# A change to a kernel

A Trainium2 kernel in Tile for eight cores. Each change is traced through the code before it is run; then its result is given, and at the end why.

## The inputs

From the reference program:

~~~python
kernel_name = 'mk_flamingo_gated_d1_seqx_r4_a84ed0'
~~~

The reference program's inputs, by name, type and shape, before any split over the cores:

~~~text
x: bfloat16 [1, 2048, 256]
ctx_768: bfloat16 [1, 1601, 192]
g_xattn: bfloat16 [1]
g_ffn: bfloat16 [1]
L0_xattn_Wq: bfloat16 [256, 256]
L0_xattn_bq: bfloat16 [256]
L0_xattn_Wk: bfloat16 [192, 256]
L0_xattn_bk: bfloat16 [256]
L0_xattn_Wv: bfloat16 [192, 256]
L0_xattn_bv: bfloat16 [256]
L0_xattn_W1: bfloat16 [256, 512]
L0_xattn_b1: bfloat16 [512]
L0_xattn_W2: bfloat16 [512, 256]
L0_xattn_b2: bfloat16 [256]
L0_ffn_Wg: bfloat16 [256, 16]
L0_ffn_bg: bfloat16 [16]
L0_ffn_w1: bfloat16 [16, 256, 256]
L0_ffn_b1: bfloat16 [16, 1]
L0_ffn_w2: bfloat16 [16, 256, 256]
L0_ffn_b2: bfloat16 [16, 1]
L0_ffn_w3: bfloat16 [16, 256, 256]
L0_ffn_b3: bfloat16 [16, 1]
~~~

## The kernel

This version passes the check below. Parts that the changes do not touch are left out, as marked.

~~~python
import concourse.tile as tile
from concourse import bass
from concourse import mybir
from concourse.kernels.custom_comms.mesh import tile_mesh_allgather_device
F32 = mybir.dt.float32
BF16 = mybir.dt.bfloat16
I32 = mybir.dt.int32
ALU = mybir.AluOpType
ACT = mybir.ActivationFunctionType
AX = mybir.AxisListType
GROUPS = [list(range(8))]
NTOK = 256
# ... lines 13 to 22 left out
class CountingPE:
    def __init__(self, pe):
        self.pe, self.cols = pe, 0.0
    def matmul(self, out, lhsT, rhs, **kw):
# ... lines 27 to 29 left out
        self.cols += n * lhsT.shape[0] / 128
        return self.pe.matmul(out, lhsT=lhsT, rhs=rhs, **kw)
    def transpose(self, out, in_, ident):
        self.cols += in_.shape[0] * in_.shape[0] / 128
# ... lines 34 to 36 left out
def robust(tc, nc, ins, out, P, Q):
    V, S, G, T = nc.vector, nc.scalar, nc.gpsimd, nc.tensor
    C = 64
    with (
        tc.sbuf_pool(name="r_const", bufs=1) as cp,
        tc.sbuf_pool(name="r_work", bufs=1) as wp,
        tc.sbuf_pool(name="r_rot", bufs=3) as rp,
        tc.psum_pool(name="r_ps", bufs=2) as pp,
    ):
# ... lines 46 to 48 left out
        ctx = ins["ctx_768"][0]
        nc.scalar.dma_start(out=ctx_sb[:, 0:4, :], in_=ctx[0:512].rearrange("(k p) d -> p k d", p=128))
# ... lines 51 to 58 left out
        nc.sync.dma_start(out=ctx_sb[:, 4:12, :], in_=ctx[512:1536].rearrange("(k p) d -> p k d", p=128))
        nc.sync.dma_start(out=ctx_sb[0:65, 12, :], in_=ctx[1536:1601])
# ... lines 61 to 103 left out
        G.affine_select(out=idf[:], in_=idf[:], compare_op=ALU.not_equal, fill=1.0, base=0,
# ... lines 105 to 121 left out
        G.affine_select(out=smask[:], in_=smask[:], compare_op=ALU.is_ge, fill=0.0, base=0,
                        pattern=[[-16, 8], [0, 8]], channel_multiplier=1)
        G.affine_select(out=smask[:], in_=smask[:], compare_op=ALU.is_ge, fill=0.0, base=15,
# ... lines 125 to 167 left out
        tp = pp.tile([128, 2, 256], BF16, tag="r_sm", name="r_tpq")
# ... lines 169 to 173 left out
        qp = pp.tile([128, 2, 256], F32, tag="r_sm", name="r_qp")
# ... lines 175 to 187 left out
        for c in range(4):
            k0, k1 = 4 * c, min(4 * c + 4, KT)
            n = min(NKEY, k1 * 128) - k0 * 128
            tA = pp.tile([128, 2, 512], BF16, tag="r_sm", name="r_tA")
# ... lines 192 to 198 left out
            for j in range(2):
                kp = pp.tile([128, 512], F32, tag="r_sm", name="r_kp")
# ... lines 201 to 205 left out
            for k in range(k0, k1):
                kn = min(128, NKEY - k * 128)
                vp = pp.tile([128, 256], F32, tag="r_sm", name="r_vp")
# ... lines 209 to 217 left out
        for t in range(2):
            for h in range(NH):
                j, a, b = h // 8, h % 8 // 2, h % 2
                for c in range(4):
                    n = min(512, NKEY - 512 * c)
                    mp = pp.tile([128, 512], F32, tag="r_sm", name="r_mp")
# ... lines 224 to 239 left out
        def scores(us):
            sc = pp.tile([128, 3, 512], F32, tag="r_big", name="r_sc")
# ... lines 242 to 253 left out
        def pv(us, pt):
            for i, (j, k, a) in enumerate(us):
                kn = min(128, NKEY - k * 128)
                if j not in accs:
                    accs[j] = pp.tile([128, 2, 256], F32, tag="r_sm", name="r_acc")
# ... lines 259 to 264 left out
        def normalize(j):
            sm = wp.tile([128, 2, 256], F32, name=f"sums{j}")
            V.stream_shuffle(out=sm[:], in_=accs[j][:], mask=shuf)
            V.reciprocal(sm[:], sm[:])
            V.tensor_tensor(out=aT[:, 2 * j : 2 * j + 2, :], in0=accs[j][:], in1=sm[:], op=ALU.mult)
# ... lines 270 to 280 left out
        hp = pp.tile([128, 4, 256], F32, tag="r_big", name="r_hp")
# ... lines 282 to 288 left out
        yp = pp.tile([128, 2, 256], F32, tag="r_sm", name="r_yp")
# ... lines 290 to 304 left out
        tpf = pp.tile([128, 2, 256], F32, tag="r_sm", name="r_tpf")
# ... lines 306 to 309 left out
        lp = pp.tile([128, 256], F32, tag="r_sm", name="r_lp")
# ... lines 311 to 359 left out
        np_ = pp.tile([128, 8], F32, tag="r_sm", name="r_np_")
# ... lines 361 to 374 left out
        slot = wp.tile([128, 256], F32, name="r_slot")
        V.tensor_tensor(out=slot[:], in0=cum[:], in1=msk[:], op=ALU.mult)
        tps = pp.tile([128, 2, 2, 16], F32, tag="r_sm", name="r_tps")
# ... lines 378 to 396 left out
        vps = pp.tile([128, 8, 2], F32, tag="r_sm", name="r_vps")
# ... lines 398 to 404 left out
        for c in range(2):
            cs = slice(512 * c, 512 * c + 512)
            gp = pp.tile([128, 2, 512], F32, tag="r_big", name="r_gp")
# ... lines 408 to 413 left out
            src = xs
            for l, dst in ((0, h1), (1, h2)):
                lp_ = pp.tile([128, 2, 512], F32, tag="r_big", name="r_lp_")
                for m in range(2):
                    T.matmul(lp_[:, m, :], lhsT=ones[:], rhs=ebr[:, l, 8 * c : 8 * c + 8, :].rearrange("p e s -> p (e s)"),
                             start=True, stop=False, skip_group_check=True)
                for e in range(8):
                    for m in range(2):
                        for k in range(2):
                            T.matmul(lp_[:, m, 64 * e : 64 * e + 64],
                                     lhsT=we[l][:, 8 * c + e, k, m * 128 : m * 128 + 128],
                                     rhs=src[:, k, 512 * c + 64 * e : 512 * c + 64 * e + 64],
                                     start=False, stop=(k == 1), skip_group_check=True)
                S.activation(dst[:, :, cs], lp_[:], ACT.Relu)
                src = dst
            y3 = pp.tile([128, 4, 256], F32, tag="r_big", name="r_y3")
            for e in range(8):
                for k in range(2):
                    T.matmul(y3[64 * (e % 2) : 64 * (e % 2) + 64, e // 2, :],
                             lhsT=h2[:, k, 512 * c + 64 * e : 512 * c + 64 * e + 64],
                             rhs=we[2][:, 8 * c + e, k, :], start=(k == 0), stop=(k == 1), skip_group_check=True)
            for i in range(4):
                I = 4 * c + i
                V.tensor_scalar(out=yS[:, I, :], in0=y3[:, i, :], scalar1=b3c[:, I : I + 1], scalar2=vs[:, I : I + 1],
                                op0=ALU.add, op1=ALU.mult)
            stp = pp.tile([128, 4, 256], BF16, tag="r_sm", name="r_stp")
            for i in range(4):
                for t in range(2):
                    T.transpose(stp[:, i, t * 128 : t * 128 + 128],
                                Sb[:, t, 8 * c + 2 * i : 8 * c + 2 * i + 2, :].rearrange("p e s -> p (e s)"), idb[:])
            S.copy(ST[:, 4 * c : 4 * c + 4, :], stp[:])
        op = pp.tile([128, 2, 256], F32, tag="r_sm", name="r_op")
        res = wp.tile([128, 2, 256], BF16, name="r_res")
        for t in range(2):
            for i in range(8):
                T.matmul(op[:, t, :], lhsT=ST[:, i, t * 128 : t * 128 + 128], rhs=yS[:, i, :],
                         start=(i == 0), stop=(i == 7), skip_group_check=True)
            V.scalar_tensor_tensor(out=res[:, t, :], in0=op[:, t, :], scalar=tg[:, 1:2], in1=x1[:, t, :],
                                   op0=ALU.mult, op1=ALU.add)
        every = wp.tile([128, 8, 512], BF16, name="r_every")
        tile_mesh_allgather_device(tc, every[:], res[:].rearrange("p t d -> p (t d)"), "R p f -> S p R f", replica_groups=GROUPS)
        nc.sync.dma_start(out=out[0].rearrange("(r t p) d -> p r t d", r=8, p=128),
                          in_=every[:].rearrange("p r (t d) -> p r t d", t=2))
def kernel(tc, ins, outs):
    nc = tc.nc
    out = outs[0]
    ins = {k: v[tuple(slice(None) for _ in v.shape)] for k, v in ins.items()}
    P = "L0_xattn_"
    Q = "L0_ffn_"
    with tc.sbuf_pool(name="flag", bufs=1) as fp:
        flag = fp.tile([1, 1], I32, name="flag")
        fast(tc, nc, ins, out, P, Q, flag)
        rv = nc.values_load(flag[0:1, 0:1], min_val=0, max_val=1)
        with tc.If(rv > 0):
            robust(tc, nc, ins, out, P, Q)
def fast(tc, nc, ins, out, P, Q, flag):
    V, S, G, T = nc.vector, nc.scalar, nc.gpsimd, CountingPE(nc.tensor)
    S.preload_act_table_set("natural_log_exp_and_others")
    KT, NKEY = 5, 4 * 128 + 65
    with (
        tc.sbuf_pool(name="const", bufs=1) as cp,
        tc.sbuf_pool(name="work", bufs=1) as wp,
        tc.sbuf_pool(name="rot", bufs=3) as rp,
        tc.manual_schedule(),
    ):
        x_sb = wp.tile([128, 2, 256], BF16, name="x_sb")
        ctx_sb = wp.tile([128, KT, 192], BF16, name="ctx_sb")
        ctx = ins["ctx_768"][0]
        wk = wp.tile([96, 2, 256], BF16, name="wk")
        wv = wp.tile([96, 2, 256], BF16, name="wv")
        wq = wp.tile([128, 2, 256], BF16, name="wq")
        bqr = wp.tile([128, 256], BF16, name="bqr")
        V.memset(bqr[:], 0.0)
        def load_ctx(eng, k0, k1):
            eng.dma_start(out=ctx_sb[:, k0:k1, :], in_=ctx[128 * k0 : 128 * k1].rearrange("(k p) d -> p k d", p=128))
        nc.sync.dma_start(out=x_sb[:], in_=ins["x"][0].rearrange("(t p) d -> p t d", p=128))
        load_ctx(S, 0, 2)
        nc.sync.dma_start(out=wk[:], in_=ins[P + "Wk"].rearrange("(k p) d -> p k d", p=96))
        S.dma_start(out=wq[:], in_=ins[P + "Wq"].rearrange("(k p) d -> p k d", p=128))
        nc.sync.dma_start(out=bqr[0:1], in_=ins[P + "bq"].unsqueeze(0))
# ... lines 494 to 506 stand in the diff
        V.memset(onb[:], 1.0)
        epsc = cp.tile([128, 1], F32, name="epsc")
        V.memset(epsc[:], EPS)
        ctT = wp.tile([96, 2, KT * 128], BF16, name="ctT")
        vA = wp.tile([128, KT, NH, 17], BF16, name="vA")
        G.memset(vA[:, :, :, 16:17], 1.0)
        kvs = wp.tile([128, 256 + 272], BF16, name="kvs")
        kvr = wp.tile([128, 8, 256 + 272], BF16, name="kvr")
        G.memset(kvs[:, 256:528].rearrange("p (h d) -> p h d", d=17)[:, :, 16:17], 1.0)
        par_i = cp.tile([128, 2], I32, name="par_i")
        par = cp.tile([128, 2], F32, name="par")
        gx_b = wp.tile([128, 2], BF16, name="gx_b")
        nc.sync.dma_start(out=gx_b[:, 0:1], in_=ins["g_xattn"].partition_broadcast(128))
        nc.sync.dma_start(out=gx_b[:, 1:2], in_=ins["g_ffn"].partition_broadcast(128))
        w1f = wp.tile([128, 2, 512], BF16, name="w1f")
        nc.sync.dma_start(out=w1f[:], in_=ins[P + "W1"].rearrange("(k p) d -> p k d", p=128))
        bvc = wp.tile([128, 2], BF16, name="bvc")
        nc.sync.dma_start(out=bvc[:], in_=ins[P + "bv"].rearrange("(k p) -> p k", p=128))
        b1r = wp.tile([1, 512], BF16, name="b1r")
        nc.sync.dma_start(out=b1r[:], in_=ins[P + "b1"].unsqueeze(0))
        w2f = wp.tile([128, 4, 256], BF16, name="w2f")
        nc.sync.dma_start(out=w2f[:], in_=ins[P + "W2"].rearrange("(k p) d -> p k d", p=128))
        b2r = wp.tile([1, 256], BF16, name="b2r")
        nc.sync.dma_start(out=b2r[:], in_=ins[P + "b2"].unsqueeze(0))
        wg_b = wp.tile([128, 2, 16], BF16, name="wg_b")
        nc.sync.dma_start(out=wg_b[:], in_=ins[Q + "Wg"].rearrange("(k p) e -> p k e", p=128))
        eb = wp.tile([1, 2, 16], BF16, name="eb")
        nc.sync.dma_start(out=eb[:, 0, :], in_=ins[Q + "b1"].rearrange("e o -> o e"))
        nc.sync.dma_start(out=eb[:, 1, :], in_=ins[Q + "b2"].rearrange("e o -> o e"))
        eb3 = wp.tile([128, 16], BF16, name="eb3")
        nc.sync.dma_start(out=eb3[:], in_=ins[Q + "b3"].rearrange("e o -> (e o)").partition_broadcast(128))
        we = [wp.tile([128, NE, 2, 256], BF16, name="e" + n) for n in ("w1", "w2", "w3")]
        idf = cp.tile([128, 128], F32, name="idf")
        G.tensor_copy(idf[:], idb[:])
        tri = cp.tile([128, 128], BF16, name="tri")
        G.affine_select(out=tri[:], in_=onb[:, 0:128], compare_op=ALU.is_ge, fill=0.0, base=0,
                        pattern=[[1, 128]], channel_multiplier=-1)
        def blockmask(name, n, w):
            t = cp.tile([128, n], F32, name=name)
            G.memset(t[:], 1.0)
            G.affine_select(out=t[:], in_=t[:], compare_op=ALU.is_ge, fill=0.0, base=0,
                            pattern=[[-w, n]], channel_multiplier=1)
            G.affine_select(out=t[:], in_=t[:], compare_op=ALU.is_ge, fill=0.0, base=w - 1,
                            pattern=[[w, n]], channel_multiplier=-1)
            return t
        smask = blockmask("smask", 8, 16)
        vm = blockmask("vm", 4, 32)
        blk = cp.tile([128, 2, 16], BF16, name="blk")
        G.memset(blk[:], 0.0)
        for j in range(2):
            G.tensor_copy(blk[:, j, 8 * j : 8 * j + 8], smask[:])
        iot = cp.tile([128, 25], F32, name="iot")
        G.iota(iot[:], pattern=[[1, 25]], base=0, channel_multiplier=0, allow_small_or_imprecise_dtypes=True)
        io1 = cp.tile([128, C], BF16, name="io1")
        G.iota(io1[:], pattern=[[1, C]], base=1, channel_multiplier=0, allow_small_or_imprecise_dtypes=True)
        send = wp.tile([128, 28], F32, name="send")
        G.memset(send[:], 0.0)
        G.memset(send[:, 0:1], 3.0e38)
        esum = cp.tile([128, 16], BF16, name="esum")
        tg = cp.tile([128, 2], F32, name="tg")
        ge = cp.tile([128, 2], F32, name="ge")
        b1g = cp.tile([128, 512], BF16, name="b1g")
        b2g = cp.tile([128, 256], BF16, name="b2g")
        G.memset(b1g[:], 0.0)
        G.memset(b2g[:], 0.0)
        w2g = cp.tile([128, 4, 256], BF16, name="w2g")
        b3c = cp.tile([128, 4], F32, name="b3c")
        b3t = cp.tile([128, 4, 4], F32, name="b3t")
        ebr = cp.tile([128, 2, 2, 8, C], BF16, name="ebr")
        G.memset(ebr[:], 0.0)
        wg = cp.tile([128, 2, 16], F32, name="wg")
        wgc = cp.tile([128, 2, 16], F32, name="wgc")
        xnT = wp.tile([128, 2, 2, 128], BF16, name="xnT")
        qbd = wp.tile([128, 2, 2, 2, 128], BF16, name="qbd")
        kT = wp.tile([128, 2, KT * 128], BF16, name="kT")
        x1 = wp.tile([128, 2, 256], F32, name="x1")
        xb = wp.tile([128, 2, 256], BF16, name="xb")
        lgr = wp.tile([128, 2, 8, 16], F32, name="lgr")
        lgt = lgr[:, :, 0, :]
        lg = wp.tile([128, 2, 24 + 128], F32, name="lg")
# ... lines 587 to 606 left out
        with tc.psum_pool(name="ps", bufs=2) as pp:
            def sm(shape, dt, name):
                return pp.tile(shape, dt, tag="sm", name=name, bufs=1)
            def big(shape, dt, name):
                return pp.tile(shape, dt, tag="sc", name=name, bufs=3)
            class QHalf:
# ... lines 613 to 620 left out
                def trans(self):
                    tp = sm([128, 2, 128], BF16, "tpq")
# ... lines 623 to 625 left out
                def proj(self, j):
                    t = self.t
                    js = slice(j * 128, j * 128 + 128)
                    qp = sm([128, 128], F32, "qp")
                    T.matmul(qp[:], lhsT=bqr[:, js], rhs=onb[:, 0:128], start=True, stop=False)
                    for d in range(2):
                        T.matmul(qp[:], lhsT=wq[:, d, js], rhs=xnT[:, d, t, :], start=False, stop=(d == 1))
                    V.tensor_tensor(out=qbd[:, t, j], in0=qp[:].unsqueeze(1).to_broadcast([128, 2, 128]),
                                    in1=par[:].unsqueeze(2).to_broadcast([128, 2, 128]), op=ALU.mult)
            def warm(dst, n, start=True):
                w = dst.shape[-1]
                while n >= 64:
                    c = int(min(w, n))
                    T.matmul(dst[:, 0:c], lhsT=onb[:, 0:128], rhs=onb[:, 0:c], start=start, stop=True,
                             skip_group_check=True)
                    n -= c
            class KV:
# ... lines 643 to 646 left out
                def trans(self, part=None, act=False):
# ... lines 648 to 650 left out
                    if part != 1:
                        if act:
                            self.tA = big([96, 2, 512], BF16, "tA0")
                        else:
                            self.tA = sm([96, 2, 512], BF16, "tA")
# ... lines 656 to 667 left out
                def key(self, j, act=False, kp=None):
                    kp = sm([128, 512], F32, "kp") if kp is None else kp
                    for d in range(2):
                        T.matmul(kp[:, 0 : self.n], lhsT=wk[:, d, j * 128 : j * 128 + 128], rhs=ctT[:, d, self.cs],
                                 start=(d == 0), stop=(d == 1))
                    if act:
                        S.copy(kT[:, j, self.cs], kp[:, 0 : self.n])
                    else:
                        V.tensor_copy(kT[:, j, self.cs], kp[:, 0 : self.n])
            def val(*ks):
                kn = min(128, NKEY - ks[-1] * 128)
                vp = sm([128, 2, 256], F32, "vp")
                for i, k in enumerate(ks):
                    for d in range(2):
                        T.matmul(vp[0:kn, i, :], lhsT=ctT[:, d, k * 128 : k * 128 + kn], rhs=wv[:, d, :],
                                 start=(d == 0), stop=(d == 1), skip_group_check=True)
                V.tensor_copy(vA[0:kn, ks[0] : ks[-1] + 1, :, 0:16],
                              vp[0:kn, 0 : len(ks)].rearrange("p i (h d) -> p i h d", d=16))
            ownT = wp.tile([96, 2, 128], BF16, name="ownT")
            def own_trans():
                tA = sm([96, 2, 128], BF16, "tAo")
                for d in range(2):
                    T.transpose(tA[:, d, :], ctx_own[:, 96 * d : 96 * d + 96], idb[:])
                V.tensor_copy(ownT[:], tA[:])
            def own_key():
                kp = sm([128, 2, 128], F32, "kpo")
# ... lines 694 to 698 left out
            def own_val():
                vp = sm([128, 256], F32, "vpo")
# ... lines 701 to 705 left out
            def own_send():
# ... lines 707 to 734 left out
            spare = {}
            avq = []
            def scores(n, hf, us):
                sc = big([128, 2, 4, 128], F32, "sc")
                kn = 65 if us[0][0] == 6 else 128
                for h in range(2):
                    for i, (kp, j, a) in enumerate(us):
                        k, jj = (2 * kp + h, j) if kp < 6 else (12, h)
                        T.matmul(sc[0:kn, i, 2 * h : 2 * h + 2, :],
                                 lhsT=key_of(k, jj, a),
                                 rhs=qbd[32 * a : 32 * a + 32, hf, jj], start=True, stop=True, skip_group_check=True)
                pt = rp.tile([128, 2, 4, 128], BF16, name="pt", bufs=8)
                S.activation(pt[0:kn, 0 : len(us)], sc[0:kn, 0 : len(us)], ACT.Exp, scale=0.25)
                avq.append((hf, us, pt, kn))
            def av():
                hf, us, pt, kn = avq.pop(0)
                first = False
                for i, (kp, j, a) in enumerate(us):
                    for h in range(2):
                        k, jj = (2 * kp + h, j) if kp < 6 else (12, h)
                        if hf not in accs:
                            full = pp.tile([128, 512], F32, tag="acc", name="acc", bufs=1)
                            accs[hf] = full[:, 0 : NH * 17].rearrange("p (h d) -> p h d", d=17)
                            spare[hf] = full[:, NH * 17 : 512]
                            first = True
                        for b in range(2):
                            hd = 8 * jj + 2 * a + b
                            T.matmul(accs[hf][:, hd, :], lhsT=pt[0:kn, i, 2 * h + b, :], rhs=val_of(k, kn, hd),
                                     start=first, stop=False, skip_group_check=True)
                            first = False
            class Tail:
# ... lines 766 to 769 left out
                    self.at = rp.tile([128, NH, 16], BF16, name="at")
# ... lines 771 to 773 left out
                def norm(self):
                    acc = accs[self.t]
                    V.reciprocal(self.rcp[:], acc[:, :, 16:17])
                    V.tensor_tensor(out=self.at[:], in0=acc[:, :, 0:16], in1=self.rcp[:].to_broadcast([128, NH, 16]),
                                    op=ALU.mult)
                def trans(self):
                    ap_ = sm([128, 2, 128], BF16, "ap_")
# ... lines 781 to 783 left out
                def hidden(self, h, act, hp=None):
                    hp = sm([128, 2, 128], F32, "hp") if hp is None else hp.rearrange("p (i k) -> p i k", i=2)
# ... lines 786 to 797 left out
                def out_tok(self, part):
                    t = self.t
                    if part == 0 and t == 0:
                        self.yp = sm([128, 256], F32, "yp")
# ... lines 802 to 811 left out
                def out_dim_x(self):
                    for d in range(2):
                        ds = slice(d * 128, d * 128 + 128)
                        T.matmul(self.yT[:, d, :], lhsT=x_sb[:, self.t, ds], rhs=idb[:], start=(d == 0), stop=False,
                                 skip_group_check=True)
                        T.matmul(self.yT[:, d, :], lhsT=b2g[:, ds], rhs=onb[:, 0:128], start=False, stop=False,
                                 skip_group_check=True)
                def out_dim(self, d, act):
                    t = self.t
                    if d == 0 and t == 0:
                        self.yT = sm([128, 2, 128], F32, "yT")
                        self.out_dim_x()
                    yT = self.yT
                    ds = slice(d * 128, d * 128 + 128)
                    for m in range(4):
                        T.matmul(yT[:, d, :], lhsT=w2g[:, m, ds], rhs=self.hT[:, m, :], start=False, stop=(m == 3),
# ... lines 828 to 835 left out
                def logits(self):
                    lp = sm([128, 16], F32, "lp")
# ... lines 838 to 841 left out
                def spread(self):
                    lr = sm([128, 128], F32, "lr")
# ... lines 844 to 862 left out
                S.activation(ge[:], ge[:], ACT.Exp)
            def gate_c():
                V.tensor_scalar(out=ge[:], in0=ge[:], scalar1=1.0, scalar2=None, op0=ALU.add)
                V.reciprocal(ge[:], ge[:])
                V.tensor_scalar(out=tg[:], in0=ge[:], scalar1=-2.0, scalar2=1.0, op0=ALU.mult, op1=ALU.add)
                V.tensor_scalar(out=b2g[0:1], in0=b2r[:], scalar1=tg[0:1, 0:1], scalar2=None, op0=ALU.mult)
            def setup_w2():
                V.tensor_scalar(out=w2g[:], in0=w2f[:], scalar1=tg[:, 0:1], scalar2=None, op0=ALU.mult)
            def setup_b1():
                bp = sm([1, 512], F32, "bp")
                for d in range(2):
                    T.matmul(bp[:], lhsT=bvc[:, d : d + 1], rhs=w1f[:, d, :], start=(d == 0), stop=(d == 1))
                V.tensor_tensor(out=b1g[0:1], in0=bp[:], in1=b1r[:], op=ALU.add)
            def setup_wg():
                V.tensor_copy(wg[:], wg_b[:])
                wgm = sm([128, 16], F32, "wgm")
                for d in range(2):
                    T.matmul(wgm[:], lhsT=onb[:, 0:128], rhs=wg_b[:, d, :], start=(d == 0), stop=(d == 1))
                V.scalar_tensor_tensor(out=wgc[:], in0=wgm[:].unsqueeze(1).to_broadcast([128, 2, 16]),
                                       scalar=-1.0 / 256, in1=wg[:], op0=ALU.mult, op1=ALU.add)
            def setup_small():
                with nc.allow_low_precision("0 and 1"):
                    V.tensor_reduce(out=esum[:], in_=idb[:].rearrange("p (s e) -> p e s", e=16), axis=AX.X, op=ALU.add)
                V.tensor_tensor(out=b3t[:], in0=eb3[:].rearrange("p (i e) -> p i e", e=4),
                                in1=vm[:].unsqueeze(1).to_broadcast([128, 4, 4]), op=ALU.mult)
                V.tensor_reduce(out=b3c[:], in_=b3t[:], axis=AX.X, op=ALU.add)
                for h in range(2):
                    for l in range(2):
                        hh = h if l == 0 else 1 - h
                        V.tensor_copy(ebr[0:1, h, l], eb[:, l, 8 * hh : 8 * hh + 8].unsqueeze(2).to_broadcast([1, 8, C]))
            sqk = wp.tile([128, 2, KT * 128], BF16, name="sqk")
            sqo = wp.tile([128, 256], BF16, name="sqo")
            sqq = wp.tile([128, 2, 2, 2, 128], BF16, name="sqq")
            nkq = wp.tile([128, 2, 16], F32, name="nkq")
            def squares():
                G.memset(sqk[:, :, NKEY:], 0.0)
                for j in range(2):
                    G.tensor_tensor(out=sqk[:, j, 0:NKEY], in0=kT[:, j, 0:NKEY], in1=kT[:, j, 0:NKEY], op=ALU.mult)
                G.tensor_tensor(out=sqo[:], in0=kvs[:, 0:256], in1=kvs[:, 0:256], op=ALU.mult)
                G.tensor_tensor(out=sqq[:], in0=qbd[:], in1=qbd[:], op=ALU.mult)
            def norm_k():
                np_ = sm([128, KT + 1, 16], F32, "nkp")
                for i in range(KT + 1):
                    for j in range(2):
                        sq = sqk[:, j, 128 * i : 128 * i + 128] if i < KT else sqo[:, 128 * j : 128 * j + 128]
                        T.matmul(np_[:, i, :], lhsT=sq, rhs=blk[:, j, :], start=(j == 0), stop=(j == 1),
                                 skip_group_check=True)
                V.tensor_reduce(out=nkq[:, 0, :], in_=np_[:].rearrange("p i e -> p e i"), axis=AX.X, op=ALU.max)
            def norm_q():
                np_ = sm([128, 2, 16], F32, "nqp")
                for t in range(2):
                    for i in range(4):
                        T.matmul(np_[:, t, :], lhsT=sqq[:, t, i // 2, i % 2, :], rhs=blk[:, i // 2, :],
                                 start=(i == 0), stop=(i == 3), skip_group_check=True)
                V.tensor_reduce(out=nkq[:, 1, :], in_=np_[:].rearrange("p t e -> p e t"), axis=AX.X, op=ALU.max)
            def norm_send():
                np_ = sm([16, 2, 128], F32, "nkT")
                for i in range(2):
                    T.transpose(np_[:, i, :], nkq[:, i, :], idf[:])
                V.tensor_reduce(out=send[0:16, 26:28], in_=np_[:], axis=AX.X, op=ALU.max)
            q0, q1 = QHalf(0), QHalf(1)
            kv = [KV(c) for c in range(2)]
            q0.stats()
            V.tensor_scalar(out=par_i[:, 1:2], in0=pi[:], scalar1=4, scalar2=1,
                            op0=ALU.logical_shift_right, op1=ALU.bitwise_and)
            V.tensor_copy(par[:, 1:2], par_i[:, 1:2])
            V.tensor_scalar(out=par[:, 0:1], in0=par[:, 1:2], scalar1=-1.0, scalar2=1.0, op0=ALU.mult, op1=ALU.add)
            wm0 = big([128, 2, 512], F32, "wm0")
            warm(wm0[:, 0, :], 2560)
            q0.ln.rstd()
            q0.apply()
            kv[0].trans(act=True)
            warm(wm0[:, 0, 0:128], 256)
            q0.trans()
            warm(wm0[:, 0, 0:128], 256)
            kv[0].key(0, act=True, kp=wm0[:, 1, :])
            q0.proj(0)
            full = [(kp, j, a) for kp in range(6) for j in range(2) for a in range(4)]
            short = [(6, 0, a) for a in range(4)]
            seq = []
# ... lines 943 to 951 stand in the diff
                22: [setup_small], 23: [norm_k], 24: [norm_q], 25: [norm_send],
            }
            bg1 = {
                2: [t0.norm], 4: [t0.trans], 6: [lambda: t0.hidden(0, False)],
                8: [lambda: t0.hidden(1, False)], 10: [lambda: t0.out_tok(0)], 11: [lambda: t0.out_tok(1)],
                12: [t0.keep], 13: [lambda: t0.out_dim(0, False)], 14: [lambda: t0.out_dim(1, False)],
                15: [t0.ln.rstd_a], 16: [t0.ln.rstd_b], 17: [t0.logits],
# ... lines 959 to 964 stand in the diff
                scores(n, hf, us)
                local = n if hf == 0 else n - n0
                if hf == 0:
                    lag = 6 if n < 8 else 5 if n < 10 else 4 if n < 12 else 3
                else:
                    lag = 3 if local < 23 else 2 if local < 25 else 1
                while len(avq) > lag:
# ... lines 972 to 984 stand in the diff
            wmt = big([128, 2, 512], F32, "wmt")
            yy = big([128, 2, 512], F32, "yy")
            zz = big([128, 2, 512], F32, "zz")
            t1.yp = yy[:, 0, 0:256]
            t1.norm()
            t1.out_tok_x()
            warm(wmt[:, 0, :], 768)
            t1.trans()
            t1.yT = pp.tile([128, 2, 128], F32, tag="acc", name="yT1", bufs=1)
            t1.out_dim_x()
            warm(wmt[:, 0, :], 256)
            t1.hidden(0, False, zz[:, 0, 0:256])
            t1.hidden(1, True, zz[:, 1, 0:256])
            warm(wmt[:, 0, :], 128)
            t1.out_tok(0)
            t1.out_tok(1)
            t1.ln.rstd_a()
            t1.out_dim(0, True)
            t1.out_dim(1, True)
            t1.ln.rstd_b()
            warm(wmt[:, 0, :], 512)
            t1.logits()
            warm(wmt[:, 0, :], 256)
            t1.spread()
            warm(wmt[:, 0, :], 512 * 7)
            t1.sort(0)
            V.tensor_scalar(out=nmx[:], in0=send[:, 1:2], scalar1=-1.0, scalar2=None, op0=ALU.mult)
            junk = rp.tile([128, 2, 128], F32, name="junk")
            S.activation(junk[:], lg[:, :, 24:152], ACT.Exp, bias=nmx[:], accum_out=send[:, 25:26])
            t1.sort(1)
            t1.sort(2)
            own3 = wp.tile([128, 3, 8], F32, name="own3")
            own = wp.tile([128, 3], F32, name="own")
            with tc.collective(replica_groups=GROUPS, shared_outs=[recv[:]], sems=1) as cc:
                cc.remote_dma_broadcast_einops(recv[:], send[:], remote_sem=cc.sems[0], repeat="R p f -> S p R f")
                V.tensor_tensor(out=own3[:], in0=send[:, 1:25].rearrange("p (j s) -> p j s", s=8),
                                in1=smask[:].unsqueeze(1).to_broadcast([128, 3, 8]), op=ALU.mult)
                V.tensor_reduce(out=own[:], in_=own3[:], axis=AX.X, op=ALU.add)
                t1.keep()
                t1.lnx()
                cc.wait_inc(cc.sems[0], 16, acquire=[recv[:]])
        with tc.psum_pool(name="px", bufs=8, reuse_waits="tile") as px:
            def bank(shape, dt, name):
                return px.tile(shape, dt, tag="b", name=name)
            cnt = wp.tile([128, 3], F32, name="cnt")
            selc = wp.tile([128, 3], F32, name="selc")
            selb = wp.tile([128, 1], BF16, name="selb")
            oh = wp.tile([16, 25], F32, name="oh")
            thr = wp.tile([16, 1], F32, name="thr")
            mk = wp.tile([128, 2, 16], BF16, name="mk")
            rk = wp.tile([128, 2, 16], BF16, name="rk")
            Sb = wp.tile([128, 2, 16, C], BF16, name="Sb")
            gm = wp.tile([16, 1], F32, name="gm")
            ngm = wp.tile([16, 1], F32, name="ngm")
            w8 = wp.tile([16, 8], F32, name="w8")
            w8j = wp.tile([16, 8], F32, name="w8j")
            den = wp.tile([16, 1], F32, name="den")
            lden = wp.tile([16, 1], F32, name="lden")
            cc_ = wp.tile([16, 1], F32, name="cc_")
            pa = wp.tile([128, 2, 16], F32, name="pa")
            prb = wp.tile([128, 2, 16], BF16, name="prb")
            xs = wp.tile([128, 2, 512], BF16, name="xs")
            h1 = wp.tile([128, 2, 512], BF16, name="h1")
            h2 = wp.tile([128, 2, 512], BF16, name="h2")
            ST = wp.tile([128, 4, 256], BF16, name="ST")
            yS = wp.tile([128, 4, 256], BF16, name="yS")
            vt = wp.tile([128, 4, 4], F32, name="vt")
            vs = wp.tile([128, 4], F32, name="vs")
            b3v = wp.tile([128, 4], F32, name="b3v")
            l24s = wp.tile([128, 8], F32, name="l24s")
            l24 = wp.tile([128, 1], F32, name="l24")
            cnt4 = wp.tile([128, 1], F32, name="cnt4")
            fl1 = wp.tile([128, 1], F32, name="fl1")
            flm = wp.tile([128, 2], F32, name="flm")
            flb = wp.tile([128, 1], BF16, name="flb")
            res = [wp.tile([128, 256], BF16, name=f"res{t}") for t in range(2)]
            every = [wp.tile([128, 8, 256], BF16, name=f"every{t}") for t in range(2)]
            lps = {}
            def bias(h):
                for m in range(2):
# ... lines 1065 to 1121 left out
            warm(wmx, 512 * 5)
# ... lines 1123 to 1130 left out
            warm(wmx, 512)
# ... lines 1132 to 1138 left out
            warm(wmx, 512)
# ... lines 1140 to 1143 left out
            warm(wmx, 512)
# ... lines 1145 to 1204 left out
~~~

## The check

Each version is built for the chip and then run in the instruction-level simulator with its race detector on. The run must end, and the outputs must be finite and agree with the reference within bounds. A version can fail by a data race, a semaphore race, a deadlock, NaN or inf, wrong values, a read of memory that it has not written, or a refusal by the build. The simulator fills memory that was never written with NaN and refuses most reads of bytes that still belong to an earlier tile. Tile gives a tile its slot at its first write; tiles of one tag take their slots in the order in which the code first writes them, while other ready work may be reordered; a deadlock over slots is found when the kernel is built.

## Change 1, to the kernel above

~~~diff
--- before.py
+++ after.py
@@ -494,13 +494,13 @@
         nc.sync.dma_start(out=wv[:], in_=ins[P + "Wv"].rearrange("(k p) d -> p k d", p=96))
         load_ctx(nc.sync, 2, 4)
         nc.sync.dma_start(out=ctx_sb[0:65, 4, :], in_=ctx[1536:1601])
-        pid = nc.sync.partition_id()
-        ctx_own = wp.tile([128, 192], BF16, name="ctx_own")
-        nc.sync.dma_start(out=ctx_own[:], in_=ctx[bass.ds(pid * 128 + 512, 128)])
         idb = cp.tile([128, 128], BF16, name="idb")
         G.memset(idb[:], 0.0)
         G.affine_select(out=idb[:], in_=idb[:], compare_op=ALU.not_equal, fill=1.0, base=0,
                         pattern=[[-1, 128]], channel_multiplier=1)
+        pid = G.partition_id()
+        ctx_own = wp.tile([128, 192], BF16, name="ctx_own")
+        G.dma_start(out=ctx_own[:], in_=ctx[bass.ds(pid * 128 + 512, 128)])
         pi = cp.tile([128, 1], I32, name="pi")
         G.iota(pi[:], pattern=[[0, 1]], base=0, channel_multiplier=1)
         onb = cp.tile([128, 512], BF16, name="onb")
@@ -943,9 +943,11 @@
             for hf, part in ((0, full[0:16] + short + full[16:]), (1, short + full)):
                 seq += [(hf, part[i : i + 2]) for i in range(0, len(part), 2)]
             t0, t1 = Tail(0), Tail(1)
+            def fill():
+                warm(wma, 384)
             bg0 = {
-                1: [lambda: q0.proj(1), lambda: kv[0].key(1), own_trans], 2: [own_key, own_val, own_send],
-                3: [kv[1].trans, lambda: kv[1].key(0)], 4: [lambda: kv[1].key(1)], 5: [lambda: val(0, 1)],
+                1: [lambda: q0.proj(1), fill, lambda: kv[0].key(1), fill], 2: [own_trans, fill, own_key, fill, own_val, own_send, fill],
+                3: [kv[1].trans, fill, fill, fill, lambda: kv[1].key(0), fill], 4: [lambda: kv[1].key(1), fill], 5: [lambda: val(0, 1), fill],
                 6: [lambda: val(2, 3)], 7: [lambda: val(4)], 8: [q1.stats], 9: [own_recv, q1.ln.rstd_a],
                 10: [q1.ln.rstd_b], 12: [q1.apply], 14: [q1.trans, gate_a], 15: [lambda: q1.proj(0), gate_b],
                 16: [lambda: q1.proj(1), gate_c], 18: [setup_w2], 19: [squares], 20: [setup_wg], 21: [setup_b1],
@@ -959,6 +961,7 @@
                 18: [t0.spread], 19: [lambda: t0.sort(0)], 20: [lambda: t0.sort(1)],
                 21: [lambda: t0.sort(2)], 22: [t0.lnx],
             }
+            wma = pp.tile([128, 512], F32, tag="acc", name="wma", bufs=1)
             n0 = sum(1 for hf, _ in seq if hf == 0)
             want = T.cols
             for n, (hf, us) in enumerate(seq):
@@ -972,13 +975,12 @@
                     av()
                 for f in (bg0 if hf == 0 else bg1).get(local, ()):
                     f()
-                want = max(want + 904 * 1.2, T.cols - 200)
+                want = max(want + 904 * (1.5 if n < 9 else 1.2), T.cols - 200)
                 if T.cols < want:
                     if hf in spare:
                         warm(spare[hf], want - T.cols, start=False)
                     else:
-                        wm = sm([128, 512], F32, "wm")
-                        warm(wm, want - T.cols)
+                        warm(wma, want - T.cols)
             assert local >= max(bg1), local
             while avq:
                 av()
~~~

### Trace

1. Inventory.
- Hunk 1: `pid`, the tile `ctx_own` and its load move behind the `idb` build. `nc.sync` becomes `G` for both the partition id and the DMA. Tiles touched: `ctx_own` [128,192] BF16 and `idb`.
- Hunk 2: `fill` is added, issuing `warm(wma, 384)`. The `bg0` entries 1 to 5 gain `fill` calls, and `own_trans` goes from entry 1 to entry 2.
- Hunk 3: `wma` [128,512] F32 is made with tag "acc", bufs=1, before the loop.
- Hunk 4: the step allowance is 904 * 1.5 for n < 9. The `else` arm loses its fresh `sm` tile `wm` and writes `wma` instead.

2. Hunk 1: is the load legal on `G`, and who writes `ctx_own` before its read? `G.dma_start(out=ctx_own[:], in_=ctx[bass.ds(pid * 128 + 512, 128)])` is a plain BF16 copy, DRAM to SBUF, with no transpose or cast. The Trainium skill's DMA page allows plain copies on the GpSimd queue. The offset register now belongs to the engine that issues the DMA. For pid 0 the rows are 512..639 and for pid 7 they are 1408..1535, inside the 1601 rows. `own_trans` reads `ctx_own[:, 96 * d : 96 * d + 96]`, with the load earlier in the code, so Tile puts its wait there. Closed.

3. Hunk 1, neighbours on `G`: the `idb` memset and affine_select come before the load, and the `pi` iota follows. None touches `ctx_own`. The move costs only time.

4. Hunk 2: does the move of `own_trans` break an order? Entry 2 is now `own_trans, fill, own_key, fill, own_val, own_send, fill`. `ownT` is written by `V.tensor_copy(ownT[:], tA[:])` ahead of `own_key`. The order of writer and readers is kept. The lambdas for `kv[0].key(1)` and `q0.proj(1)` stay in entry 1.

5. Hunk 2: does `fill` see `wma`? `fill` is a closure, called from the loop, while `wma` is assigned before the loop. The name is bound by then. Each `fill` issues one matmul of 384 columns into `wma` with `start=True`: `onb` supplies both operands, and the output is fp32 within one 2 KiB bank. Legal. Nobody reads `wma`, so its content does not matter.

6. Hunk 3: which tiles share tag "acc", bufs=1? They are, in the order of first writes, `wma`, the tile `full` named "acc" for hf 0, the same for hf 1, and `yT1`. There is one slot. `wma` gets it at its first write, which is a warm at n=0 or the first `fill` at n=1. The next holder gets the slot only when all accessors of `wma` are done.

7. When is hf 0's `full` first written? `lag = 6 if n < 8`, and the loop is `while len(avq) > lag: av()`. At n=0 the queue has 1 entry, at n=5 it has 6, at n=6 it has 7, so the first `av` runs at n=6. It makes `full` and writes it with `T.matmul(accs[hf][:, hd, :], ...)`. From here `spare[0]` exists.

8. Is `wma` written at n ≥ 6 within hf 0? `fill` stands only in entries 1 to 5, and the `av` at n=6 precedes the `if hf in spare` test. From n=6 the hf 0 filler therefore goes to `spare[0]`. Within hf 0 the last access to `wma` is at n=5, so the slot would be free for n=6 if nothing came later.

9. Does anything come later? `spare` is keyed by hf. Each half has 48 + 4 = 52 units, so 26 steps, and n0 = 26. At the end of hf 0 (n=25) lag is 3, and three hf 0 entries are left in `avq`. At n=26 (hf 1, local 0) `scores` makes 4, and `av` pops one of hf 0. At n=27 and n=28 it pops the other two. At n=29 (local 3) it pops the first hf 1 entry and only then creates `accs[1]` and `spare[1]`. So at local 0, 1 and 2 `hf in spare` is false, and the arm `warm(wma, want - T.cols)` is taken if `T.cols < want`.

10. Is `T.cols < want` true at n=26? `self.cols += n * lhsT.shape[0] / 128` is printed; the computation of `n` is left out, and is taken as the moving column count. `scores` issues 4 matmuls whose `rhs` is `qbd[32 * a : 32 * a + 32, hf, jj]`, 2 × 128 = 256 columns over 32 rows, counting 64 each, 256 in all. One `av` issues 8 matmuls of 17 columns over 128 rows, which makes 136. `bg1` has no entry for local 0 or 1. The step adds 392.

11. The allowance at n=26 is `904 * 1.2` = 1084.8. The line `max(..., T.cols - 200)` keeps T.cols at most 200 above `want` at the end of the test of n=25, since warming only brings T.cols up to about `want`. After n=26, T.cols is at most old want + 592, while `want` is at least old want + 1084.8. The deficit is at least 492, well above the 64 in `while n >= 64`. At least one matmul into `wma` is issued at n=26, and more at n=27, where 392 is again far below 1084.8.

12. What does this make of the slot? The accessors of `wma` include the warm matmuls at n=26 to 28. Its release waits for them. `full` of hf 0 has to be written at n=6 into the only slot of the tag, so the matmul at n=6 waits for the release of `wma`. Both are TensorE instructions under `tc.manual_schedule()`, with n=6 in front of n=26 in the queue; the Trainium skill's TensorE page says that matmuls start in program order. The n=6 matmul waits for an instruction that stands behind it.

13. Could another order resolve it? Putting the n=26 warm in front of n=6 would break the written order that the manual schedule keeps. Giving `wma` the slot a second time is not possible either: a tile takes its slot once, at its first write. The replaced code made a new `wm` in tag "sm" on each call, released at once, and so had no such long lifetime. The question from step 9 ends in a cycle.

14. Hunk 4, the 1.5: it raises the filler for n < 9 to 1356 per step. Only the amounts written to `wma` (n < 6) and `spare[0]` (n = 6 to 8) change. The `spare` writes use `start=False` on columns 272..511, apart from the accumulated ones. Harmless.

15. Weighing: the DMA move and the reordered `bg0` hold up. The single-slot tag "acc" does not: `wma` is still written at n=26, after hf 0's accumulator needed the slot at n=6. This does not depend on timing. The forecast is a slot deadlock, found when the kernel is built.

Verdict before the run: it deadlocks (chance of passing: 4 in 100).

### Result

The version deadlocked.

~~~text
concourse.bass_interp.DeadlockException: Deadlock detected!
Tile acc_398 (needed by I-399, InstMatmult from kernel.py::31) is waiting for a slot of tag 'acc' (without tag= or offset=, a tile's tag is its name) of pool 'ps' (bufs=1); all of that tag's slots are held by wma_285.
If the tiles on a line above must be live at the same time, raise bufs= for their tag or give some of them another tag.
Core 0, ins I-400, InstMatmult from kernel.py::31 deadlocked waiting for instruction I-399, InstMatmult from kernel.py::31 to start in instruction I-400
Core 0, ins I-401, InstMatmult from kernel.py::31 deadlocked waiting for instruction I-399, InstMatmult from kernel.py::31 to start in instruction I-401
~~~

## Trying a fix

Steps 9 to 12 found this fault: `acc_398`, first written by I-399, is hf 0's `full`; `wma_285` holds the one 'acc' slot. I-400 and I-401 wait behind I-399. Hf 1's filler before `spare[1]` exists needs another tile: a fresh "sm" tile, as before the change.

~~~diff
--- before.py
+++ after.py
@@ -980,6 +980,9 @@
                     if hf in spare:
                         warm(spare[hf], want - T.cols, start=False)
+                    elif hf == 0:
+                        warm(wma, want - T.cols)
                     else:
-                        warm(wma, want - T.cols)
+                        wm = sm([128, 512], F32, "wm")
+                        warm(wm, want - T.cols)
             assert local >= max(bg1), local
             while avq:
~~~

`wma` is now last written at n=5, before the first `av` writes `full` at n=6, so its release stands ahead of that write. At hf 1, local 0 to 2, `wm` takes one bank of "sm", already part of the pool; `norm_send` is finished and `t0.yp` comes only at local 10. PSUM stays at eight banks. The remaining risk is a use of `pid` or an order in left-out lines that the first deadlock hid. Chance of passing: 88 in 100.

The patched version passed the check.

The run confirms that no slot deadlock is left and that the check passes; the patched version was not run on a chip. The patch cures the fault: `wma` has no access after n=5. It gives up a part of hunk 4, since the fillers at local 0 to 2 of hf 1 take a fresh "sm" tile again and wait for that slot. The DMA move and the 1.5 were not tested alone.

## Why change 1 failed

A slot frees only after the last access to its tile, so a single-slot tag needs each holder's accesses to end before the next holder's first write. The rule comes from the language; the message names the waiting tile and the holder, not the late accesses that keep the slot held. Before the change, the printed code gave tag "acc" to the accumulators and `yT1` alone, and in this loop each filler outside `spare` made its own short-lived `wm` in tag "sm".

On a chip. The build stops while the instructions are being ordered, so no program exists and nothing reaches a chip.

The trace in hindsight. Steps 9 to 12 decided it, and they hold: the leftover entries of hf 0, the false test `hf in spare`, and the deficit that forces a late write of `wma`. Step 10 assumed the computation of `n`, which stands in lines left out, and said so; the height of `key_of`'s operand is unprinted too. The message confirms the pair of tiles but not these counts. The patch takes only the writes of hf 1 away from `wma`, and the slot deadlock is gone, so those late writes made the cycle. The patched version carries the DMA move and the `bg0` reordering as they stood, so the doubts closed in steps 2 to 4 are supported in the simulator. No second fault showed.

To carry over. When a filler tile is given the single-slot tag of an accumulator, list every later write of it across all halves of the loop, including the steps where the next half's accumulator does not exist yet; under `tc.manual_schedule()`, one such write after the accumulator's first write on the same engine closes a cycle.
